# A change to a kernel

A Trainium2 kernel in raw Bass. Each change is traced through the code before it is run; then its result is given, and at the end why.

## The inputs

From the reference program:

~~~python
kernel_name = 'mk_prb_d1_jaxref_r4_89bd38'
~~~

The reference program's inputs, by name, type and shape:

~~~text
L0_attn_x: float32 [32, 512, 256]
L0_attn_Wq: float32 [256, 256]
L0_attn_bq: float32 [256]
L0_attn_Wk: float32 [256, 256]
L0_attn_bk: float32 [256]
L0_attn_Wv: float32 [256, 256]
L0_attn_bv: float32 [256]
L0_attn_Wo: float32 [256, 256]
L0_attn_bo: float32 [256]
L0_attn_token_positions: int32 [512]
L0_ffn_W_r: float32 [256, 256]
L0_ffn_W_k: float32 [256, 256]
L0_ffn_W_v: float32 [256, 256]
L0_ffn_mu_r: float32 [256]
L0_ffn_mu_k: float32 [256]
~~~

## The kernel

This version passes the check below. Parts that the changes do not touch are left out, as marked.

~~~python
from contextlib import ExitStack
import numpy as np
import concourse.bass as bass
from concourse import mybir
F32 = mybir.dt.float32
F32R = mybir.dt.float32r
BF16 = mybir.dt.bfloat16
ALU = mybir.AluOpType
ACT = mybir.ActivationFunctionType
B, S, D = 32, 512, 256
H, DK = 16, 16
P = 128
TT = S // P
DC = D // P
GH = 4
NG = H // GH
SLOTS = H // 2
LANE = 64
# ... lines 19 to 25 stand in the diff
VROW = DK + 1
LOADS = 16 * 6
TURNS = 12
EXPS = 12
EPS = 1e-5
NEG = -1e30
AT = {
    "load_x": 462, "stats0": 318, "stats1": 323, "stats2": 366, "stats3": 408, "aggr": 414, "rstd": 435, "center0": 554,
    "center1": 558, "center2": 577, "center3": 580, "T0": 538, "T1": 592, "read_T0": 619, "read_T1": 694, "low_T0": 476,
# ... lines 35 to 41 stand in the diff
    "F1": 1511, "F1+": 1529, "read_F0": 1452, "read_F1": 1454, "load_y": 1887, "y_bias": 1731, "y_gate": 2011,
    "gather0": 2880, "gather1": 3006, "recip": 3139, "spread": 3080, "spread_read": 3339, "normalize": 3252,
    "attn_hi": 3133, "attn_lo": 3239, "O0": 3247, "O0+": 3280, "O1": 3249, "O1+": 3331, "read_O0": 3364,
    "read_O1": 3370, "store": 3707,
}
MAX_AT = [
    [1281, 1434, 1461, 1530, 1549, 1559, 1602, 1607, 1635, 1654, 1714, 1721],
    [1739, 1751, 1761, 1778, 1815, 1817, 1818, 1826, 1833, 1843, 1846, 1866],
    [1877, 1907, 1918, 1968, 1998, 2002, 2014, 2025, 2036, 2045, 2083, 2096],
    [2105, 2114, 2139, 2141, 2194, 2195, 2213, 2244, 2251, 2273, 2296, 2301],
]
TURN_AT = [
    [1340, 1443, 1449, 1460, 1478, 1479, 1485, 1489, 1491, 1553, 1554, 1594],
    [1634, 1766, 1772, 1777, 1828, 1844, 1895, 1937, 1939, 1967, 2026, 2042],
    [2125, 2158, 2174, 2189, 2207, 2208, 2209, 2210, 2212, 2230, 2234, 2252],
    [2274, 2279, 2287, 2303, 2304, 2322, 2325, 2326, 2338, 2341, 2349, 2359],
]
M_AT = [[1773], [1991], [2124], [2511]]
# ... lines 60 to 65 stand in the diff
    [2270, 2293, 2352, 2373, 2419, 2489, 2521, 2529, 2555, 2560, 2607, 2612],
    [2671, 2672, 2684, 2691, 2751, 2758, 2766, 2777, 2779, 2786, 2799, 2803],
]
EXP_AT = [
    [1934, 1936, 1938, 1954, 1970, 1977, 1989, 2009, 2027, 2037, 2071, 2072],
    [2077, 2080, 2142, 2146, 2255, 2260, 2268, 2269, 2432, 2439, 2454, 2470],
    [2471, 2475, 2514, 2516, 2525, 2527, 2574, 2581, 2643, 2644, 2647, 2665],
    [2685, 2720, 2752, 2754, 2757, 2760, 2762, 2764, 2765, 2768, 2780, 2800],
]
# ... lines 75 to 81 stand in the diff
EXP_UNITS = [(kt, 2 * r + s, 1) for kt in (0, 1) for s in range(2) for r in range(2)]
EXP_UNITS += [(kt, 2 * r, 2) for kt in (2, 3) for r in range(2)]
# ... lines 84 to 86 left out
def batch_at(t, b, s):
    if t % SPAN != s:
        return None
    n = b - t // SPAN
    return n if 0 <= n < B else None
def parity_at(t, par):
    return (par + t // SPAN) % 2
def slots_of(g):
    return 4 * (g % 2) + 2 * (g // 2)
def past(count):
    return max(count, 0)
def latest(*names):
    return max(names, key=lambda name: AT[name + "+"] if name + "+" in AT else AT[name])
RING = sorted([(AT[u] % SPAN, i, u, None) for i, u in enumerate(UNITS)]
# ... lines 101 to 103 left out
    at = [i for i, (_, _, u, k) in enumerate(RING) if u == name and k == g][0]
# ... lines 105 to 115 left out
def layer_kernel(nc, x, wq, wk, wv, wo, wr, wf, wc, bq, bk, bv, bo, mu_r, mu_k, cos_t, sin_t, out):
    with ExitStack() as ctx:
# ... lines 118 to 121 left out
        def sem(name):
            return ctx.enter_context(nc.semaphore(name))
        max_ps = psum("max_ps", [P, MAX_BANKS, S])
# ... lines 125 to 129 left out
        weights = {}
        for name in ("q", "k", "v", "o", "r", "f", "c"):
            weights[name] = [sb(f"w{name}_{part}", [P, DC, D], F32R) for part in ("hi", "lo")]
        cos_sb, sin_sb = sb("cos_sb", [P, S]), sb("sin_sb", [P, S])
        ident = sb("ident", [P, P])
        causal = sb("causal", [P, S], BF16)
        bias_q, bias_k = sb("bias_q", [P, 2]), sb("bias_k", [P, 2])
        mur_sb, muk_sb = sb("mur_sb", [P, DC]), sb("muk_sb", [P, DC])
        rest_r, rest_k = sb("rest_r", [P, DC]), sb("rest_k", [P, DC])
        bo_sb = sb("bo_sb", [P, D])
        minus_half = sb("minus_half", [P, TT])
        q_stack = [sb(f"q_stack{i}", [P, SLOTS, S], F32R) for i in range(2)]
        k_stack = [sb(f"k_stack{i}", [P, SLOTS, S], F32R) for i in range(2)]
        p_first = sb("p_first", [P, GH, S])
        p_second = sb("p_second", [P, GH, S - P])
# ... lines 145 to 147 left out
        v_sb = sb("v_sb", [P, 2, TT * H * VROW + 32 - VROW])
# ... lines 149 to 152 left out
        av_sb = sb("av_sb", [P, 2, S])
        num = sb("num", [P, 2, S])
        sums = sb("sums", [P, 64])
# ... lines 156 to 164 stand in the diff
        mb_hi, mb_lo = sb("mb_hi", [P, DC, S], F32R), sb("mb_lo", [P, DC, S], F32R)
        ga_hi, ga_lo = sb("ga_hi", [P, DC, S], F32R), sb("ga_lo", [P, DC, S], F32R)
# ... lines 167 to 172 stand in the diff
        w_in, c_in = sem("w_in"), sem("c_in")
        w_hi, w_lo, consts, zeroed, ones, blank = (sem(n) for n in ("w_hi", "w_lo", "consts", "zeroed", "ones", "blank"))
        full = {u: sem(f"full_{u}") for u in UNITS + ("M",)}
        free = {u: sem(f"free_{u}") for u in UNITS + ("M",)}
        max_full, max_done = sem("max_full"), sem("max_done")
        exp_full, exp_done, masked = sem("exp_full"), sem("exp_done"), sem("masked")
# ... lines 179 to 185 stand in the diff
        ln_step, ln_aggr, ln_stats, ln_root, ln_rstd, xn_ready = (sem(n) for n in ("ln_step", "ln_aggr", "ln_stats", "ln_root", "ln_rstd", "xn_ready"))
        weighted, cleared = sem("weighted"), sem("cleared")
# ... lines 188 to 194 stand in the diff
        last_of_f, last_of_o = latest("F0", "F1"), latest("O0", "O1")
        def program(eng, batch):
            for b in range(B + LATE):
                batch(b, b % 2)
        def exp_view(u):
            kt, bank = EXP_UNITS[u][0], exp_ps[:, u % EXP_BANKS, :]
# ... lines 201 to 244 stand in the diff
                                sp.wait_ge(ready, NG * n + g + 1)
                                own = q_stack[parity_at(SEND_AT[g][i], par)]
                                sp.dma_start(lane_rows(own, TERM_ROWS + i, slots_of(g), 2), part[:, :].bitcast(F32)).then_inc(m_rows, 16)
# ... lines 248 to 270 stand in the diff
                        sp.dma_start(out_tiles[n], y[parity_at(AT["store"], par)][:, :, :]).then_inc(stored, 16)
# ... lines 272 to 290 stand in the diff
                    pe.wait_ge(free[before[0]], before[1])
            TERMS = ((0, 0), (0, 1), (1, 0))
            def features(bank, hi_lo, w, cols, c):
                for m, (i, j) in enumerate(TERMS):
                    last = nc.tensor.matmul(bank, weights[w][j][:, c, cols:cols + P], hi_lo[i][:, c, :],
                                            start=c == 0 and m == 0, stop=c == 1 and m == 2)
                return last
            def tokens(bank, hi_lo, w, a, k):
                for m, (c, i, j) in enumerate((c, i, j) for c in range(DC) for i, j in TERMS):
# ... lines 300 to 308 stand in the diff
                    c = int(name[1])
                    for a in range(TT):
                        last = nc.tensor.transpose(bank_of(name)[:, P * a:P * a + P], x_in[:, a, P * c:P * c + P], ident[:, :])
# ... lines 312 to 328 left out
            def half(name, k):
# ... lines 330 to 333 left out
                hi_lo, w = {"V": ((xa_hi, xa_lo), "v"), "R": ((mb_hi, mb_lo), "r"),
                            "F": ((ga_hi, ga_lo), "c"), "O": ((xa_hi, xa_lo), "o")}[name[0]]
                return tokens(bank_of(name), hi_lo, w, 2 * int(name[1]) + k, k)
            def score_max(n, par, g, t):
# ... lines 338 to 343 stand in the diff
                pe.wait_ge(max_done, past(turn - (MAX_BANKS - 1)))
                for a, qt in enumerate(tiles):
                    keys = max(2 * P, P * (qt + 1))
                    last = nc.tensor.matmul(max_ps[:, t % MAX_BANKS, 2 * P * a:2 * P * a + keys],
# ... lines 348 to 378 left out
            def batch(b, par):
                for s in STEPS:
                    for g in range(NG):
# ... lines 382 to 390 left out
                        if (n := batch_at(M_AT[g][0], b, s)) is not None:
                            claim(b, "M", g)
                            pe.wait_ge(max_done, TURNS * (NG * n + g + 1))
                            nc.tensor.transpose(bank_of("M", g)[0:GH * TT, 0:P], mx[:, g % 2, :], ident[:, :]).then_inc(full["M"], 1)
                    for name in UNITS:
                        if (n := batch_at(AT[name], b, s)) is not None:
# ... lines 397 to 419 stand in the diff
                act.wait_ge(exp_full, EXPS * group + u + 1)
                if u in (0, 4, 8, 10):
                    act.wait_ge(av_done, past(TT * (group - 1) + kt + 1))
# ... lines 423 to 425 left out
            def batch(b, par):
                for s in STEPS:
                    for g in range(NG):
                        for u, t in enumerate(EXP_AT[g]):
                            if (n := batch_at(t, b, s)) is not None:
                                exponentials(n, g, u)
# ... lines 432 to 437 stand in the diff
                            act.wait_ge(m_rows, past(32 * (NG * n + g)))
                            nc.scalar.activation(negm_hi[:, :], bank_of("M", g)[0:GH * TT, 0:P], ACT.Copy, scale=-1.0).then_inc(negm_ready, 1)
                    for a in range(TT):
                        if (n := batch_at(AT[f"center{a}"], b, s)) is not None:
                            if a == 0:
                                act.wait_ge(ln_rstd, n + 1)
                            nc.scalar.activation(x_in[:, a, :], x_in[:, a, :], ACT.Identity, scale=rstd[:, a:a + 1],
                                                 bias=shift[:, a:a + 1]).then_inc(xn_ready, 1)
                    for c in range(DC):
# ... lines 447 to 463 stand in the diff
                        if (n := batch_at(AT[name], b, s)) is not None:
# ... lines 465 to 470 stand in the diff
                                act.wait_ge(mixed_k, DC * (n + 1))
                            else:
                                act.wait_ge(free["T0"], n + 1)
# ... lines 474 to 476 left out
                            else:
                                act.wait_ge(full[last_of_r], past(n))
                            nc.scalar.activation(mb_hi[:, :, :], mix[:, :, :], ACT.Copy).then_inc(mix_hi, 1)
# ... lines 480 to 486 stand in the diff
                        act.wait_ge(free["K1"], n + 1)
                        nc.scalar.activation(relu_k[:, :, :], relu_k[:, :, :], ACT.Square).then_inc(ksq, 1)
                    if (n := batch_at(AT["ksq_hi"], b, s)) is not None:
# ... lines 490 to 492 left out
                    for k in range(2):
                        if (n := batch_at(AT[f"read_R{k}"], b, s)) is not None:
                            act.wait_ge(full[f"R{k}"], n + 1)
                            act.wait_ge(y_ready, past(n))
                            nc.scalar.activation(r_sb[:, 2 * k:2 * k + 2, :].rearrange("p a d -> p (a d)"),
                                                 bank_of(f"R{k}"), ACT.Tanh, scale=0.5).then_inc(free[f"R{k}"], 1)
                    if (n := batch_at(AT["attn_hi"], b, s)) is not None:
# ... lines 500 to 509 stand in the diff
                        for t, at in enumerate(TURN_AT[g]):
                            if (n := batch_at(at, b, s)) is not None:
                                group = NG * n + g
# ... lines 513 to 532 left out
                    if (n := batch_at(AT["aggr"], b, s)) is not None:
                        dve.wait_ge(ln_step, TT * (n + 1))
                        dve.wait_ge(ln_rstd, past(n))
                        for a in range(TT):
                            last = nc.vector.bn_aggr(mv[:, a, :], stats[:, a, :])
# ... lines 538 to 540 left out
                        nc.vector.tensor_scalar(veps[:, :], mv[:, :, 1], EPS, None, ALU.add).then_inc(ln_stats, 1)
                    for c in range(DC):
                        if (n := batch_at(AT[f"low_T{c}"], b, s)) is not None:
# ... lines 544 to 549 stand in the diff
                                                               ALU.mult, ALU.add).then_inc((mixed_k, free[f"T{c}"])[i], 1)
                    for i, (letter, bias) in enumerate((("Q", bias_q), ("K", bias_k))):
                        for h, half in enumerate("AB"):
                            if (n := batch_at(AT[f"rope_{letter}{half}"], b, s)) is not None:
                                dve.wait_ge(full[letter + half], n + 1)
                                if h == 0:
                                    dve.wait_ge(qk_hi, past(2 * n + i))
                                    dve.wait_ge(qk_lo, past(2 * n + i))
                                for dst, table in ((rot, cos_sb), (tmp, sin_sb)):
                                    last = nc.vector.scalar_tensor_tensor(dst[:, h, :], bank_of(letter + half), bias[:, h:h + 1],
                                                                          table[:, :], ALU.add, ALU.mult)
                                last.then_inc(free[letter + half], 1)
                    for k in range(2):
                        if (n := batch_at(AT[f"read_F{k}"], b, s)) is not None:
                            dve.wait_ge(full[f"F{k}"], n + 1)
                            dve.wait_ge(r_ready, n + 1)
# ... lines 566 to 598 stand in the diff
            nc.gpsimd.memset(ident[:, :], 0.0).then_inc(blank, 1)
            nc.gpsimd.memset(causal[:, :], 0.0).then_inc(blank, 1)
# ... lines 601 to 603 left out
            nc.gpsimd.affine_select(out=causal[:, S - P:S], in_=causal[:, S - P:S], compare_op=ALU.is_ge, fill=NEG,
                                    base=0, pattern=[[-1, P]], channel_multiplier=1).then_inc(consts, 1)
            nc.gpsimd.memset(minus_half[:, :], -0.5).then_inc(consts, 1)
            nc.gpsimd.memset(mx[:, :, :], 0.0).then_inc(consts, 1)
# ... lines 608 to 617 stand in the diff
                        for kt in range(TT):
                            if (n := batch_at(MASK_AT[g][kt], b, s)) is not None:
# ... lines 620 to 639 left out
                    for i, (letter, mix) in enumerate((("k", mix_k), ("r", mix_r))):
                        if (n := batch_at(AT[f"mix_{letter}_lo"], b, s)) is not None:
# ... lines 642 to 653 stand in the diff
                        nc.gpsimd.tensor_scalar(act_sb[:, :], act_sb[:, :], 0.5, 0.5, ALU.mult, ALU.add).then_inc(r_ready, 1)
# ... lines 655 to 660 stand in the diff
                        own = y[parity_at(AT["y_gate"], par)]
                        pool.wait_ge(y_biased, n + 1)
                        pool.wait_ge(free["F0"], n + 1)
                        pool.wait_ge(free["F1"], n + 1)
# ... lines 665 to 671 stand in the diff
    import concourse.bacc as _bacc
# ... lines 673 to 676 left out
    half, pair, head = _np.meshgrid(_np.arange(2), _np.arange(8), _np.arange(8), indexing="ij")
    even = ((half * 8 + head) * DK + 2 * pair).ravel()
    perm = _np.concatenate([even, even + 1])
    q, j, d, par = _np.meshgrid(_np.arange(2), _np.arange(4), _np.arange(DK), _np.arange(2), indexing="ij")
# ... lines 681 to 705 left out
~~~

## The check

Each version is built for the chip and then run in the instruction-level simulator with its race detector on. The run must end, and the outputs must be finite and agree with the reference within bounds. A version can fail by a data race, a semaphore race, a deadlock, NaN or inf, wrong values, a read of memory that it has not written, or a refusal by the build. The simulator fills memory that was never written with NaN and refuses most reads of bytes that still belong to an earlier tile.

## Change 1, to the kernel above

~~~diff
--- before.py
+++ after.py
@@ -19,7 +19,8 @@
 TERM_ROWS = 62
 ALL_ROWS = 64
 SPAN = 1024
-GATHER = 16 * 6
+GATHER = 16 * 4
+SUMS = 16 * 2
 UNIT_BANKS = 2
 EXP_BANKS = 2
 MAX_BANKS = 3
@@ -35,7 +36,7 @@
     "low_T1": 547, "mix_k0": 495, "mix_r0": 531, "mix_k1": 568, "mix_r1": 584, "mix_k_hi": 767, "mix_k_lo": 973,
     "mix_r_hi": 1103, "mix_r_lo": 1300, "QA": 728, "QA+": 736, "QB": 739, "QB+": 743, "KA": 808, "KA+": 827, "KB": 923,
     "KB+": 935, "rope_QA": 587, "rope_QB": 616, "rope_KA": 1074, "rope_KB": 1138, "rope_add_q": 911, "split_q": 821,
-    "split_q_lo": 966, "load_q": 981, "rope_add_k": 1006, "split_k": 1038, "split_k_lo": 1155, "load_k": 1315,
+    "split_q_lo": 966, "rope_add_k": 1006, "split_k": 1038, "split_k_lo": 1155,
     "V0": 792, "V0+": 803, "V1": 860, "V1+": 861, "read_V0": 906, "read_V1": 931, "K0": 949, "K0+": 964, "K1": 1019,
     "K1+": 1062, "read_K0": 1022, "read_K1": 1187, "square": 1411, "ksq_hi": 1444, "ksq_lo": 1416, "R0": 1290,
     "R0+": 1295, "R1": 1312, "R1+": 1324, "read_R0": 1453, "read_R1": 1469, "sigmoid": 1433, "F0": 1507, "F0+": 1508,
@@ -60,6 +61,7 @@
 HIGH_AT = [[1759], [2008], [2263], [2530]]
 LOW_AT = [[1701], [2183], [2306], [2465]]
 SEND_AT = [[1909, 1920], [2176, 2254], [2481, 2508], [2705, 2874]]
+LOAD_AT = [[825, 835, 845, 855, 873, 883], [1042, 1052, 1062, 1072, 1090, 1100]]
 EXP_PE_AT = [
     [1823, 1849, 1869, 1873, 1886, 1908, 1966, 1992, 2000, 2016, 2021, 2041],
     [2078, 2082, 2097, 2103, 2126, 2135, 2190, 2193, 2196, 2222, 2233, 2253],
@@ -75,7 +77,7 @@
 MASK_AT = [[2017, 2069, 2116, 2178], [2216, 2243, 2442, 2445], [2449, 2594, 2604, 2617], [2639, 2821, 2832, 2887]]
 AV_AT = [[1999, 2091, 2101, 2140], [2289, 2374, 2386, 2406], [2520, 2674, 2676, 2744], [2804, 2826, 2833, 2837]]
 COPY_AT = [[2461], [2517], [2769], [2814]]
-GROUP_TABLES = (MAX_AT, TURN_AT, M_AT, HIGH_AT, LOW_AT, SEND_AT, EXP_PE_AT, EXP_AT, MASK_AT, AV_AT, COPY_AT)
+GROUP_TABLES = (MAX_AT, TURN_AT, M_AT, HIGH_AT, LOW_AT, SEND_AT, LOAD_AT, EXP_PE_AT, EXP_AT, MASK_AT, AV_AT, COPY_AT)
 STEPS = sorted({t % SPAN for t in list(AT.values()) + [t for table in GROUP_TABLES for row in table for t in row]})
 UNITS = ("T0", "T1", "QA", "QB", "KA", "KB", "V0", "V1", "K0", "K1", "R0", "R1", "F0", "F1", "O0", "O1")
 LATE = max(max(AT.values()), max(t for table in GROUP_TABLES for row in table for t in row)) // SPAN
@@ -156,9 +158,9 @@
         rec = sb("rec", [P, 2, S])
         bv_rows = sums[:, 0:2]
         bv_wide = rec[:, :, 0:P]
-        rscratch = nc.dram_tensor("rscratch", (SLOTS, 2, S), F32, kind="Internal").ap()
+        nothing = num[0:16, 0, :]
+        rscratch = nc.dram_tensor("rscratch", (SLOTS, 2, 2 * S), F32, kind="Internal").ap()
         x_in = sb("x_in", [P, TT, D])
-        relu_k = x_in[:, :, :].rearrange("p a d -> p (a d)").rearrange("p (c t) -> p c t", c=DC)
         stats, mv = sb("stats", [P, TT, 6]), sb("mv", [P, TT, 2])
         veps, rstd, minus_mean, shift = (sb(n, [P, TT]) for n in ("veps", "rstd", "minus_mean", "shift"))
         xa_hi, xa_lo = sb("xa_hi", [P, DC, S], F32R), sb("xa_lo", [P, DC, S], F32R)
@@ -167,6 +169,7 @@
         act_sb = sb("act_sb", [P, DC * S])
         r_sb = act_sb[:, :].rearrange("p (a d) -> p a d", a=TT)
         mix_k, mix_r = sb("mix_k", [P, DC, S]), sb("mix_r", [P, DC, S])
+        relu_k = mix_k
         rot, tmp = sb("rot", [P, 2, S]), sb("tmp", [P, 2, S])
         parts = sb("parts", [P, 2, 2, S], F32R)
         y = [sb(f"y{i}", [P, TT, D]) for i in range(2)]
@@ -179,7 +182,7 @@
         av_done, av_copied = sem("av_done"), sem("av_copied")
         negm_ready, m_rows = sem("negm_ready"), sem("m_rows")
         q_loaded, k_loaded = sem("q_loaded"), sem("k_loaded")
-        gathered, recip_done, r_written, r_read = sem("gathered"), sem("recip_done"), sem("r_written"), sem("r_read")
+        gathered, summed, recip_done, r_written, r_read = sem("gathered"), sem("summed"), sem("recip_done"), sem("r_written"), sem("r_read")
         attn_ready, attn_hi, attn_lo = sem("attn_ready"), sem("attn_hi"), sem("attn_lo")
         stored = sem("stored")
         x_loaded, y_loaded, y_biased, y_ready = sem("x_loaded"), sem("y_loaded"), sem("y_biased"), sem("y_ready")
@@ -188,7 +191,7 @@
         xn_lo = sem("xn_lo")
         mixed_k, mix_hi, mix_lo = sem("mixed_k"), sem("mix_hi"), sem("mix_lo")
         rope_done, qk_hi, qk_lo = sem("rope_done"), sem("qk_hi"), sem("qk_lo")
-        bv_full, bo_ready = sem("bv_full"), sem("bo_ready")
+        bv_full, bo_ready, mu_in, shares = sem("bv_full"), sem("bo_ready"), sem("mu_in"), sem("shares")
         ksq, ksq_hi, ksq_lo, r_ready = sem("ksq"), sem("ksq_hi"), sem("ksq_lo"), sem("r_ready")
         last_of_x = latest("QA", "QB", "KA", "KB", "V0", "V1")
         last_of_r, last_of_k = latest("R0", "R1"), latest("K0", "K1")
@@ -201,44 +204,36 @@
             if kt < 2:
                 return bank[:, 0:S - P * kt].unsqueeze(1)
             return bank.rearrange("p (h t) -> p h t", h=2)
+        def rows_of(stack, r, slot, slots):
+            return stack[r:P:8, slot:slot + slots, :].rearrange("r h t -> r (h t)").bitcast(F32)
         block = ctx.enter_context(nc.Block())
         @block.sync
         def _(sp):
             x_tiles = x.rearrange("b (a p) d -> b p a d", p=P)
             out_tiles = out.rearrange("b (a p) d -> b p a d", p=P)
+            sp.dma_start(x_in[:, :, :], x_tiles[0]).then_inc(x_loaded, 16)
             for n, (name, w) in enumerate((("q", wq), ("k", wk), ("v", wv), ("o", wo), ("r", wr), ("f", wf), ("c", wc))):
                 raw = (p_first if n < 4 else p_second)[:, :, :].rearrange("p h t -> p (h t)")
                 sp.dma_start(raw[:, 512 * (n % 4):512 * (n % 4) + 512], w.rearrange("p c d -> p (c d)")).then_inc(w_in, 16)
-            for dst, src in ((cos_sb, cos_t), (sin_sb, sin_t), (bias_q, bq), (bias_k, bk), (mur_sb, mu_r), (muk_sb, mu_k)):
-                sp.dma_start(dst[:, :], src).then_inc(c_in, 16)
-            sp.dma_start(bo_sb[:, :], bo.unsqueeze(0).to_broadcast([P, D])).then_inc(c_in, 16)
-            for q in range(2):
-                for e in range(2):
-                    part = bv[P * q + LANE * e:P * q + LANE * e + LANE]
-                    sp.dma_start(bv_rows[LANE * q:LANE * q + LANE, e:e + 1], part.unsqueeze(1)).then_inc(c_in, 16)
-            def rows_of(stack, r, slot, slots):
-                return stack[r:P:8, slot:slot + slots, :].rearrange("r h t -> r (h t)").bitcast(F32)
             def lane_rows(stack, r, slot, slots):
                 return stack[r:P:LANE, slot:slot + slots, :].rearrange("r h t -> r (h t)").bitcast(F32)
-            def load_terms(stack, part, terms, loaded):
-                for term in terms:
-                    for ab in range(2):
-                        sp.dma_start(rows_of(stack, 2 * term + ab, 0, SLOTS), parts[:, part, ab, :].bitcast(F32)).then_inc(loaded, 16)
+            def prepare():
+                sp.wait_ge(consts, 6)
+                sp.wait_ge(w_in, 16 * 7)
+                for stack in k_stack + q_stack:
+                    for r in (6, 7):
+                        sp.dma_start(stack[r:P:8, :, :].bitcast(F32), nothing.unsqueeze(1).to_broadcast([16, SLOTS, S])).then_inc(zeroed, 16)
+                sp.wait_ge(zeroed, 16 * 8)
+                for stack in k_stack:
+                    for r in (TERM_ROWS, TERM_ROWS + 1):
+                        sp.dma_start(lane_rows(stack, r, 0, SLOTS), v_sb[0:SLOTS, 0, 0:S * 2]).then_inc(ones, 16)
+                sp.wait_ge(ones, 64)
             def batch(b, par):
                 for s in STEPS:
-                    if (n := batch_at(AT["load_x"], b, s)) is not None:
-                        sp.wait_ge(ksq_hi, past(n))
-                        sp.wait_ge(ksq_lo, past(n))
+                    if n := batch_at(AT["load_x"], b, s):
+                        sp.wait_ge(full["T0"], past(n))
+                        sp.wait_ge(full["T1"], past(n))
                         sp.dma_start(x_in[:, :, :], x_tiles[n]).then_inc(x_loaded, 16)
-                    for i, (name, stack, hi_terms, lo_terms, loaded) in enumerate((("load_q", q_stack, (0, 2), (1,), q_loaded),
-                                                                                   ("load_k", k_stack, (0, 1), (2,), k_loaded))):
-                        if (n := batch_at(AT[name], b, s)) is not None:
-                            own = stack[parity_at(AT[name], par)]
-                            sp.wait_ge(exp_full, past(EXPS * NG * (n - 1)))
-                            sp.wait_ge(qk_hi, 2 * n + i + 1)
-                            load_terms(own, 0, hi_terms, loaded)
-                            sp.wait_ge(qk_lo, 2 * n + i + 1)
-                            load_terms(own, 1, lo_terms, loaded)
                     for g in range(NG):
                         for i, (part, ready) in enumerate(((negm_hi, negm_ready), (negm_lo, free["M"]))):
                             if (n := batch_at(SEND_AT[g][i], b, s)) is not None:
@@ -248,23 +243,24 @@
                     for q in range(2):
                         if (n := batch_at(AT[f"gather{q}"], b, s)) is not None:
                             sp.wait_ge(av_copied, NG * n + 2 * q + 2)
-                            sp.wait_ge(attn_lo, past(n))
-                            sp.wait_ge(attn_hi, past(n))
-                            sp.wait_ge(r_written, past(16 * n))
+                            sp.wait_ge(r_written, past(32 * n))
+                            for r in range(2):
+                                first, at = 64 * r + 32 * q, 64 * r + 16
+                                sp.dma_start(sums[first:first + 32, :], av_sb[at:at + 33:32, :, :]).then_inc(summed, 16)
+                            sp.wait_ge(attn_ready, past(n))
                             for j in range(GH):
                                 first, at = 64 * (j // 2) + 32 * q + 16 * (j % 2), 32 * j
                                 sp.dma_start(num[first:first + 16, :, :], av_sb[at:at + 16, :, :]).then_inc(gathered, 16)
-                            for r in range(2):
-                                first, at = 64 * r + 32 * q, 64 * r + 16
-                                sp.dma_start(sums[first:first + 32, :], av_sb[at:at + 33:32, :, :]).then_inc(gathered, 16)
                     if (n := batch_at(AT["spread"], b, s)) is not None:
                         sp.wait_ge(recip_done, n + 1)
                         sp.wait_ge(r_read, past(16 * n))
-                        sp.dma_start(rscratch.rearrange("h e (a t) -> (h e a) t", a=8), sums[:, :]).then_inc(r_written, 16)
+                        for copy in range(2):
+                            sp.dma_start(rscratch[:, copy, :].rearrange("h (a t) -> h a t", t=64), sums[:, :]).then_inc(r_written, 16)
                     if (n := batch_at(AT["spread_read"], b, s)) is not None:
-                        sp.wait_ge(r_written, 16 * (n + 1))
-                        sp.wait_ge(attn_ready, past(n))
-                        sp.dma_start(rec[:, :, :], rscratch.unsqueeze(1).to_broadcast([SLOTS, DK, 2, S])).then_inc(r_read, 16)
+                        sp.wait_ge(r_written, 32 * (n + 1))
+                        sp.wait_ge(attn_hi, past(n))
+                        sp.wait_ge(attn_lo, past(n))
+                        sp.dma_start(rec[:, :, :], rscratch.rearrange("h c e -> (h c) e").unsqueeze(1).to_broadcast([2 * SLOTS, DK // 2, 2 * S])).then_inc(r_read, 16)
                     if (n := batch_at(AT["store"], b, s)) is not None:
                         sp.wait_ge(free["O0"], n + 1)
                         sp.wait_ge(free["O1"], n + 1)
@@ -272,19 +268,12 @@
                     if (n := batch_at(AT["load_y"], b, s)) is not None:
                         sp.wait_ge(stored, past(16 * (n - 1)))
                         sp.dma_start(y[parity_at(AT["load_y"], par)][:, :, :], x_tiles[n]).then_inc(y_loaded, 16)
-            sp.wait_ge(consts, 5)
-            sp.wait_ge(zeroed, 4)
-            for stack in k_stack:
-                for r in (TERM_ROWS, TERM_ROWS + 1):
-                    sp.dma_start(lane_rows(stack, r, 0, SLOTS), v_sb[0:SLOTS, 0, 0:S * 2]).then_inc(ones, 16)
-            sp.wait_ge(ones, 64)
+            prepare()
             program(sp, batch)
             sp.wait_ge(stored, 16 * B)
         @block.tensor
         def _(pe):
-            pe.wait_ge(consts, 5)
-            pe.wait_ge(w_hi, 7)
-            pe.wait_ge(w_lo, 7)
+            pe.wait_ge(consts, 6)
             def claim(b, name, g=None):
                 before = unit_before(b, name, g)
                 if before is not None:
@@ -300,9 +289,22 @@
                     last = nc.tensor.matmul(bank[:, D * k:D * k + D], hi_lo[i][:, c, P * a:P * a + P],
                                             weights[w][j][:, c, :], start=m == 0, stop=m == 5)
                 return last
+            def bias_of_values():
+                pe.wait_ge(w_in, 16 * 7)
+                pe.wait_ge(bv_full, 1)
+                for c in range(DC):
+                    last = nc.tensor.matmul(max_ps[:, 0, 0:D], bv_wide[:, c, :], p_first[:, 3, D * c:D * c + D],
+                                            start=c == 0, stop=c == DC - 1)
+                last.then_inc(bv_full, 1)
+            SPLIT = {"Q": 1, "KA": 2, "KB": 2, "V": 3, "O": 4, "R": 5, "K0": 6, "K1": 6, "F": 7}
             def unit(n, b, name):
                 claim(b, name)
                 kind = name[0]
+                if n == 0 and kind != "T":
+                    pe.wait_ge(w_hi, SPLIT[name if name in SPLIT else kind])
+                    pe.wait_ge(w_lo, SPLIT[name if name in SPLIT else kind])
+                if n == 0 and name == "QB":
+                    bias_of_values()
                 if kind == "T":
                     if name == "T0":
                         pe.wait_ge(xn_ready, TT * (n + 1))
@@ -338,6 +340,8 @@
                 turn = TURNS * (NG * n + g) + t
                 slot, tiles, r = slots_of(g) + t // 6, TURN_TILES[t % 6], t % 2
                 rows = slice(LANE * r, LANE * r + TERM_ROWS)
+                if n == 0 and g == 0 and t == 0:
+                    pe.wait_ge(ones, 64)
                 if g == 0 and t == 0:
                     pe.wait_ge(q_loaded, LOADS * (n + 1))
                     pe.wait_ge(k_loaded, LOADS * (n + 1))
@@ -397,23 +401,24 @@
                             unit(n, b, name)
                         if name + "+" in AT and batch_at(AT[name + "+"], b, s) is not None:
                             half(name, 1).then_inc(full[name], 1)
-            pe.wait_ge(bv_full, 1)
-            for c in range(DC):
-                last = nc.tensor.matmul(max_ps[:, 0, 0:D], bv_wide[:, c, :], p_first[:, 3, D * c:D * c + D],
-                                        start=c == 0, stop=c == DC - 1)
-            last.then_inc(bv_full, 1)
             program(pe, batch)
         @block.scalar
         def _(act):
-            for n, name in enumerate(("q", "k", "v", "o", "r", "f", "c")):
+            for dst, src in ((mur_sb, mu_r), (muk_sb, mu_k)):
+                nc.scalar.dma_start(dst[:, :], src).then_inc(mu_in, 16)
+            for dst, src in ((cos_sb, cos_t), (sin_sb, sin_t), (bias_q, bq), (bias_k, bk)):
+                nc.scalar.dma_start(dst[:, :], src).then_inc(c_in, 16)
+            nc.scalar.dma_start(bo_sb[:, :], bo.unsqueeze(0).to_broadcast([P, D])).then_inc(c_in, 16)
+            for q in range(2):
+                for e in range(2):
+                    part = bv[P * q + LANE * e:P * q + LANE * e + LANE]
+                    nc.scalar.dma_start(bv_rows[LANE * q:LANE * q + LANE, e:e + 1], part.unsqueeze(1)).then_inc(c_in, 16)
+            def weights_hi():
                 act.wait_ge(w_in, 16 * 7)
-                raw = (p_first if n < 4 else p_second)[:, :, :].rearrange("p h t -> p (h t)")
-                nc.scalar.activation(weights[name][0][:, :, :].rearrange("p c d -> p (c d)"),
-                                     raw[:, 512 * (n % 4):512 * (n % 4) + 512], ACT.Copy).then_inc(w_hi, 1)
-            act.wait_ge(w_lo, 7)
-            act.wait_ge(c_in, 16 * 11)
-            act.wait_ge(consts, 5)
-            act.wait_ge(bo_ready, 3)
+                for n, name in enumerate(("q", "k", "v", "o", "r", "f", "c")):
+                    raw = (p_first if n < 4 else p_second)[:, :, :].rearrange("p h t -> p (h t)")
+                    nc.scalar.activation(weights[name][0][:, :, :].rearrange("p c d -> p (c d)"),
+                                         raw[:, 512 * (n % 4):512 * (n % 4) + 512], ACT.Copy).then_inc(w_hi, 1)
             def exponentials(n, g, u):
                 kt, h0, heads = EXP_UNITS[u]
                 group = NG * n + g
@@ -432,6 +437,7 @@
                         if (n := batch_at(COPY_AT[g][0], b, s)) is not None:
                             act.wait_ge(av_done, TT * (NG * n + g + 1))
                             act.wait_ge(gathered, past(GATHER * (2 * n + g // 2)))
+                            act.wait_ge(summed, past(SUMS * (2 * n + g // 2)))
                             nc.scalar.activation(av_sb[:, g % 2, :], av_ps[:, :], ACT.Copy).then_inc(av_copied, 1)
                         if (n := batch_at(HIGH_AT[g][0], b, s)) is not None:
                             act.wait_ge(full["M"], NG * n + g + 1)
@@ -447,17 +453,22 @@
                         if (n := batch_at(AT[f"read_T{c}"], b, s)) is not None:
                             act.wait_ge(full[f"T{c}"], n + 1)
                             if c == 0:
+                                act.wait_ge(shares, 2)
                                 act.wait_ge(full[last_of_o], past(n - APART))
                                 act.wait_ge(cleared, 2 * (n + 1))
                             nc.scalar.activation(xa_hi[:, c, :], bank_of(f"T{c}"), ACT.Copy)
                             for mix, rest in ((mix_k, rest_k), (mix_r, rest_r)):
                                 nc.scalar.activation(mix[:, c, 1:S], bank_of(f"T{c}")[:, 0:S - 1], ACT.Copy,
                                                      scale=rest[:, c:c + 1]).then_inc(weighted, 1)
+                            if n == 0 and c == DC - 1:
+                                weights_hi()
                     for k in range(2):
                         if (n := batch_at(AT[f"read_V{k}"], b, s)) is not None:
                             own = v_rows(parity_at(AT[f"read_V{k}"], par))
                             act.wait_ge(full[f"V{k}"], n + 1)
                             act.wait_ge(av_done, past(TT * NG * (n - 1)))
+                            if n == 0:
+                                act.wait_ge(ones, 64)
                             nc.scalar.activation(own[:, 2 * H * k:2 * H * k + 2 * H, 0:DK],
                                                  bank_of(f"V{k}").rearrange("p (r d) -> p r d", d=DK), ACT.Copy).then_inc(free[f"V{k}"], 1)
                     for i, name in enumerate(("split_q", "split_k")):
@@ -465,6 +476,16 @@
                             act.wait_ge(rope_done, 2 * n + i + 1)
                             act.wait_ge((k_loaded, q_loaded)[i], past(LOADS * (n + i)))
                             nc.scalar.activation(parts[:, 0, :, :], rot[:, :, :], ACT.Copy).then_inc(qk_hi, 1)
+                    for i, (stack, terms, loaded) in enumerate(((q_stack, (0, 2, 1), q_loaded), (k_stack, (0, 1, 2), k_loaded))):
+                        for j, t in enumerate(LOAD_AT[i]):
+                            if (n := batch_at(t, b, s)) is not None:
+                                if j == 0:
+                                    act.wait_ge(exp_full, past(EXPS * NG * (n - 1)))
+                                    act.wait_ge(qk_hi, 2 * n + i + 1)
+                                if j == 4:
+                                    act.wait_ge(qk_lo, 2 * n + i + 1)
+                                nc.scalar.dma_start(rows_of(stack[parity_at(t, par)], 2 * terms[j // 2] + j % 2, 0, SLOTS),
+                                                    parts[:, j // 4, j % 2, :].bitcast(F32)).then_inc(loaded, 16)
                     for i, (name, mix) in enumerate((("mix_k_hi", mix_k), ("mix_r_hi", mix_r))):
                         if (n := batch_at(AT[name], b, s)) is not None:
                             if i == 0:
@@ -480,7 +501,7 @@
                     for c in range(DC):
                         if (n := batch_at(AT[f"read_K{c}"], b, s)) is not None:
                             act.wait_ge(full[f"K{c}"], n + 1)
-                            act.wait_ge(full["T1"], n + 1)
+                            act.wait_ge(mix_lo, 2 * n + 1)
                             nc.scalar.activation(relu_k[:, c, :], bank_of(f"K{c}"), ACT.Relu).then_inc(free[f"K{c}"], 1)
                     if (n := batch_at(AT["square"], b, s)) is not None:
                         act.wait_ge(free["K0"], n + 1)
@@ -500,10 +521,26 @@
                         act.wait_ge(attn_ready, n + 1)
                         m = n + APART + 1
                         act.wait_ge(full[last_of_x], min(m, B) if isinstance(n, int) else m)
-                        nc.scalar.activation(xa_hi[:, :, :], num[:, :, :], ACT.Copy).then_inc(attn_hi, 1)
+                        nc.scalar.activation(xa_hi[:, :, :], rec[:, :, :], ACT.Copy).then_inc(attn_hi, 1)
             program(act, batch)
         @block.vector
         def _(dve):
+            def weights_lo():
+                for n, name in enumerate(("q", "k", "v", "o", "r", "f", "c")):
+                    dve.wait_ge(w_hi, n + 1)
+                    raw = (p_first if n < 4 else p_second)[:, :, :].rearrange("p h t -> p (h t)")
+                    nc.vector.tensor_tensor(weights[name][1][:, :, :].rearrange("p c d -> p (c d)"),
+                                            raw[:, 512 * (n % 4):512 * (n % 4) + 512],
+                                            weights[name][0][:, :, :].rearrange("p c d -> p (c d)").bitcast(F32),
+                                            ALU.subtract).then_inc(w_lo, 1)
+                    if n == 0:
+                        dve.wait_ge(c_in, 16 * 9)
+                        dve.wait_ge(consts, 6)
+                        for c in range(DC):
+                            last = nc.vector.tensor_copy(bv_wide[:, c, :], bv_rows[:, c:c + 1].to_broadcast([P, P]))
+                        last.then_inc(bv_full, 1)
+                dve.wait_ge(bv_full, 2)
+                nc.vector.tensor_tensor(bo_sb[:, :], max_ps[:, 0, 0:D], bo_sb[:, :], ALU.add).then_inc(bo_ready, 1)
             def batch(b, par):
                 for s in STEPS:
                     for g in range(NG):
@@ -544,6 +581,8 @@
                             dve.wait_ge(weighted, 2 * DC * n + 2 * c + 2)
                             nc.vector.tensor_tensor(xa_lo[:, c, :], bank_of(f"T{c}"), xa_hi[:, c, :].bitcast(F32),
                                                     ALU.subtract).then_inc(xn_lo, 1)
+                            if n == 0 and c == DC - 1:
+                                weights_lo()
                         for i, (letter, mix, mu) in enumerate((("k", mix_k, muk_sb), ("r", mix_r, mur_sb))):
                             if (n := batch_at(AT[f"mix_{letter}{c}"], b, s)) is not None:
                                 nc.vector.scalar_tensor_tensor(mix[:, c, :], bank_of(f"T{c}"), mu[:, c:c + 1], mix[:, c, :],
@@ -566,33 +605,21 @@
                             part = r_sb[:, 2 * k:2 * k + 2, :].rearrange("p a d -> p (a d)")
                             nc.vector.tensor_tensor(part, part, bank_of(f"F{k}"), ALU.mult).then_inc(free[f"F{k}"], 1)
                     if (n := batch_at(AT["recip"], b, s)) is not None:
-                        dve.wait_ge(gathered, 2 * GATHER * (n + 1))
+                        dve.wait_ge(summed, 2 * SUMS * (n + 1))
                         nc.vector.reciprocal(sums[:, :], sums[:, :]).then_inc(recip_done, 1)
                     if (n := batch_at(AT["normalize"], b, s)) is not None:
+                        dve.wait_ge(gathered, 2 * GATHER * (n + 1))
                         dve.wait_ge(r_read, 16 * (n + 1))
-                        nc.vector.tensor_tensor(num[:, :, :], num[:, :, :], rec[:, :, :], ALU.mult).then_inc(attn_ready, 1)
+                        nc.vector.tensor_tensor(rec[:, :, :], num[:, :, :], rec[:, :, :], ALU.mult).then_inc(attn_ready, 1)
                     for k in range(2):
                         if (n := batch_at(AT[f"read_O{k}"], b, s)) is not None:
                             dve.wait_ge(full[f"O{k}"], n + 1)
                             dve.wait_ge(y_ready, n + 1)
                             part = y[parity_at(AT[f"read_O{k}"], par)][:, 2 * k:2 * k + 2, :].rearrange("p a d -> p (a d)")
                             nc.vector.tensor_tensor(part, bank_of(f"O{k}"), part, ALU.add).then_inc(free[f"O{k}"], 1)
-            for n, name in enumerate(("q", "k", "v", "o", "r", "f", "c")):
-                dve.wait_ge(w_hi, n + 1)
-                raw = (p_first if n < 4 else p_second)[:, :, :].rearrange("p h t -> p (h t)")
-                nc.vector.tensor_tensor(weights[name][1][:, :, :].rearrange("p c d -> p (c d)"),
-                                        raw[:, 512 * (n % 4):512 * (n % 4) + 512],
-                                        weights[name][0][:, :, :].rearrange("p c d -> p (c d)").bitcast(F32),
-                                        ALU.subtract).then_inc(w_lo, 1)
-            dve.wait_ge(c_in, 16 * 11)
-            dve.wait_ge(consts, 5)
+            dve.wait_ge(mu_in, 32)
             for rest, mu in ((rest_k, muk_sb), (rest_r, mur_sb)):
-                nc.vector.tensor_scalar(rest[:, :], mu[:, :], -1.0, 1.0, ALU.mult, ALU.add).then_inc(bo_ready, 1)
-            for c in range(DC):
-                last = nc.vector.tensor_copy(bv_wide[:, c, :], bv_rows[:, c:c + 1].to_broadcast([P, P]))
-            last.then_inc(bv_full, 1)
-            dve.wait_ge(bv_full, 2)
-            nc.vector.tensor_tensor(bo_sb[:, :], max_ps[:, 0, 0:D], bo_sb[:, :], ALU.add).then_inc(bo_ready, 1)
+                nc.vector.tensor_scalar(rest[:, :], mu[:, :], -1.0, 1.0, ALU.mult, ALU.add).then_inc(shares, 1)
             program(dve, batch)
         @block.gpsimd
         def _(pool):
@@ -608,10 +635,7 @@
             nc.gpsimd.memset(v_sb[:, :, :], 1.0).then_inc(consts, 1)
             nc.gpsimd.memset(mix_k[:, :, 0:1], 0.0).then_inc(cleared, 1)
             nc.gpsimd.memset(mix_r[:, :, 0:1], 0.0).then_inc(cleared, 1)
-            pool.wait_ge(c_in, 16 * 11)
-            pool.wait_ge(consts, 5)
-            for stack in k_stack + q_stack:
-                nc.gpsimd.memset(stack[:, :, :].bitcast(F32), 0.0).then_inc(zeroed, 1)
+            nc.gpsimd.memset(nothing, 0.0).then_inc(consts, 1)
             def batch(b, par):
                 for s in STEPS:
                     for g in range(NG):
@@ -642,12 +666,15 @@
                             pool.wait_ge(mix_hi, 2 * n + i + 1)
                             nc.gpsimd.tensor_tensor(mb_lo[:, :, :], mix[:, :, :], mb_hi[:, :, :].bitcast(F32),
                                                     ALU.subtract).then_inc(mix_lo, 1)
-                            pool.wait_ge(mix_lo, 2 * n + i + 1)
-                            nc.gpsimd.memset(mix[:, :, 0:1], 0.0).then_inc(cleared, 1)
+                            if i == 1:
+                                pool.wait_ge(mix_lo, 2 * n + 2)
+                                nc.gpsimd.memset(mix[:, :, 0:1], 0.0).then_inc(cleared, 1)
                     if (n := batch_at(AT["ksq_lo"], b, s)) is not None:
                         pool.wait_ge(ksq_hi, n + 1)
                         nc.gpsimd.tensor_tensor(ga_lo[:, :, :], relu_k[:, :, :], ga_hi[:, :, :].bitcast(F32),
                                                 ALU.subtract).then_inc(ksq_lo, 1)
+                        pool.wait_ge(ksq_lo, n + 1)
+                        nc.gpsimd.memset(mix_k[:, :, 0:1], 0.0).then_inc(cleared, 1)
                     if (n := batch_at(AT["sigmoid"], b, s)) is not None:
                         pool.wait_ge(free["R0"], n + 1)
                         pool.wait_ge(free["R1"], n + 1)
@@ -655,6 +682,8 @@
                     if (n := batch_at(AT["y_bias"], b, s)) is not None:
                         own = y[parity_at(AT["y_bias"], par)]
                         pool.wait_ge(y_loaded, 16 * (n + 1))
+                        if n == 0:
+                            pool.wait_ge(bo_ready, 1)
                         nc.gpsimd.tensor_tensor(own[:, :, :], own[:, :, :],
                                                 bo_sb[:, :].unsqueeze(1).to_broadcast([P, TT, D]), ALU.add).then_inc(y_biased, 1)
                     if (n := batch_at(AT["y_gate"], b, s)) is not None:
@@ -665,7 +694,7 @@
                         nc.gpsimd.tensor_tensor(own[:, :, :], own[:, :, :], r_sb[:, :, :], ALU.add).then_inc(y_ready, 1)
                     if (n := batch_at(AT["attn_lo"], b, s)) is not None:
                         pool.wait_ge(attn_hi, n + 1)
-                        nc.gpsimd.tensor_tensor(xa_lo[:, :, :], num[:, :, :], xa_hi[:, :, :].bitcast(F32), ALU.subtract).then_inc(attn_lo, 1)
+                        nc.gpsimd.tensor_tensor(xa_lo[:, :, :], rec[:, :, :], xa_hi[:, :, :].bitcast(F32), ALU.subtract).then_inc(attn_lo, 1)
             program(pool, batch)
 def kernel(**inputs):
     import numpy as _np
~~~

### Trace

1. The hunks, in order.
- Constants: `GATHER` becomes 64, `SUMS = 32` is new. `load_q` and `load_k` leave `AT`; `LOAD_AT` is added.
- Buffers: `nothing = num[0:16, 0, :]`, `rscratch` becomes (8, 2, 1024), and `relu_k` moves from `x_in` to `mix_k`. Semaphores `summed`, `mu_in` and `shares` are new.
- SP: x of batch 0 is loaded first. `prepare()` zeroes rows 6 and 7 mod 8 of the stacks by DMA. Stack loads leave for ACT. Sums and numerators are gathered on separate semaphores; `rscratch` is written twice.
- PE: start waits on `w_hi`/`w_lo` become per-unit waits; `bias_of_values` moves into unit `QB`.
- ACT: constant DMAs, `weights_hi` inside `read_T1`, stack loads; `attn_hi` reads `rec`.
- DVE: `weights_lo` inside `low_T1`; normalize writes `rec`.
- Pool: memset of `nothing`; the `mix_k` clear moves after `ksq_lo`; `y_bias` waits for `bo_ready`.

2. Stack rows. Terms fill rows `2 * term + ab` = 0..5 mod 8, so rows 6 and 7 mod 8 need zeros. Each of the 4 stacks has 2 DMAs, 8 × 16 = 128 = `16 * 8`. Source and destination are both [16, 8, 512]. Rows 62, 63, 126 and 127 of the k stacks get ones afterwards, and PE's `pe.wait_ge(ones, 64)` stands before the first score. `consts` gains one increment, `memset(nothing, 0.0)`, and the printed waits rise to 6. The zeros are ordered.

3. Gathers. Each `q` issues 2 sum DMAs (32) and 4 numerator DMAs (64). `recip` waits for 64(n+1) on `summed`, and normalize for 128(n+1) on `gathered`. COPY for g = 2 waits for 64(2n+1) and 32(2n+1), and gather1 cannot be in flight then, because it needs `av_copied` 4n+4. Do the old contents survive long enough? `num` is rewritten after `attn_ready` n, `sums` after `r_written` 32n, and `rec` after `attn_hi` and `attn_lo` n. Each last reader is covered.

4. `rscratch`. Row h, copy c holds 1024 values; `sums` row 16h + a fills a·64 onward, as the old order did. The read gives partition 16h + 8c + d the row (h, c), which is h = p // 16. The values match the old layout.

5. `relu_k = mix_k`. `read_K` waits for `mix_lo` ≥ 2n+1, which is Pool's last read of the k mix of batch n (973 comes before the r mix at 1300). Column 0 is cleared after `ksq_lo` n+1. `read_T0` of batch n waits for `cleared` 2(n+1): the 2 initial plus two per finished batch. Batch n−1's clear falls at residue 392, before `read_T0` at 619. The order holds. `load_x` for n ≥ 1 now needs only `full["T0"]` and `full["T1"]` at n, the last readers of `x_in`.

6. Removed start waits. ACT lost `act.wait_ge(w_lo, 7)`, and `p_first` is both weight staging and exponential output. Exponentials wait for `exp_full`; PE issues the first such scores at 1823, in round 1 at residue 799, after unit F0 at 483 of that round waited for `w_lo` 7. The staging reads are therefore ordered through PE. `mur_sb` is covered by `mu_in` 32 and `rest_k` by `shares` 2. `cos_sb` is covered by `c_in` 144, which `weights_lo` waits for before any rope.

7. The moved bias product. Is every wait in `weights_lo` met by something that does not itself need later DVE work? DVE in round 0 walks these steps: `low_T0` 476, `mix_k0` 495, `mix_r0` 531, `low_T1` 547, `mix_k1` 568, `mix_r1` 584, `rope_QA` 587. After `low_T1` it meets `if n == 0 and c == DC - 1: weights_lo()`. That raises `w_lo` to 7 and `bv_full` to 1, then stops at `dve.wait_ge(bv_full, 2)`. DVE is an in-order queue, so `mix_k1` and `mix_r1` wait behind it.

8. Who gives the second `bv_full`? Only `bias_of_values` on PE, called under `if n == 0 and name == "QB"`. `unit` begins with `claim(b, name)`, which runs `pe.wait_ge(free[before[0]], before[1])` before anything else. PE in round 0 reaches T0 538, T1 592, QA 728, QA+ 736, QB 739.

9. What does the `QB` claim wait for? The bodies of `unit_before` and `bank_of` are left out, but `UNIT_BANKS = 2` and `RING` sorts by residue: M2 76, O0 175, O1 177, R0 266, R1 288, M3 463, F0 483, F1 487, T0 538, T1 592, QA 728, QB 739. Two places back from QB is T1. Its release is `.then_inc((mixed_k, free[f"T{c}"])[i], 1)` with i = 1, c = 1, which is `mix_r1` at 584 on DVE. DVE has not issued it.

10. Could a different bank assignment avoid this? T0 and T1 fill the two banks by the ring's rule. If QB followed QA in one bank, the claim would need `free["QA"]`, raised by `rope_QA` at 587, also behind `weights_lo`. If QA took T1's bank, QA itself would stall on `free["T1"]`, and QB comes after QA on PE. Each reuse leads back to DVE behind the same wait.

11. Was the old order free of this? The bias product on PE and the bias sum on DVE both stood before `program`, so no claim lay between them. The change puts a claim before the PE half and puts the DVE half before the release. No other printed line raises `bv_full` or `free["T1"]`.

12. Remaining places, briefly. `max_ps` bank 0 is read by DVE before rope, and score 0 follows `q_loaded` and `k_loaded`, so that reuse would be ordered. ACT's `LOAD_AT` counts are 6 × 16 = 96 = `LOADS`, with hi parts at j < 4 and lo parts from j = 4 after `qk_lo`. `minus_half` has its reader in left-out lines and is not judged.

13. Weighing. Steps 2 to 6 close on printed waits. Steps 7 to 9 form a cycle in batch 0: DVE waits for `bv_full` 2, PE waits for `free["T1"]` 1 before producing it, and DVE raises `free["T1"]` only afterwards. It does not depend on timing and comes before any output. The forecast is a deadlock in round 0.

Verdict before the run: it deadlocks (chance of passing: 5 in 100).

### Result

The version failed with a data race.

~~~text
RaceCondition: Single-core race (core 0)
READ(minus_half) without proper synchronization with prior op WRITE(minus_half) which is Pool instruction #10, but this READ is only synchronized with Pool instructions through #6.
Prior Instruction I-30567 :  PL Memset out=[dt.float32@minus_half_set:[[4, 128], [1, 4]]] mode=Const constant=3204448256  update:S[consts]++1
Current Instruction I-30575 :  PL TensorTensor wait:S[xn_ready]>=0 out=[dt.float32@rstd_set:[[4, 128], [1, 4]]] in=[dt.float32@veps_set:[[4, 128], [1, 4]], dt.float32@minus_half_set:[[4, 128], [1, 4]]] op=AluOpType.pow  update:S[ln_root]++1
~~~

## Trying a fix

The message says that a TensorTensor reads minus_half while synchronized only through Pool #6, and Memset #10 wrote it. Pool lost pool.wait_ge(consts, 5), and program order alone does not make the write visible across its cores. The memset of nothing raises consts to 6, so one Pool wait for 6 before program covers every constant, causal included. The race also hides the cycle of steps 7 to 9: DVE waits for bv_full 2 before mix_r1 releases T1, which the QB claim likely needs. The bias sum must follow that release. Beside rope_QB, after full QB, it also follows rope_QA, so it is safe for either bank order, and it still precedes the Q and K loads that gate the first score.

~~~diff
--- before.py
+++ after.py
@@ -540,6 +540,4 @@
                             last = nc.vector.tensor_copy(bv_wide[:, c, :], bv_rows[:, c:c + 1].to_broadcast([P, P]))
                         last.then_inc(bv_full, 1)
-                dve.wait_ge(bv_full, 2)
-                nc.vector.tensor_tensor(bo_sb[:, :], max_ps[:, 0, 0:D], bo_sb[:, :], ALU.add).then_inc(bo_ready, 1)
             def batch(b, par):
                 for s in STEPS:
@@ -592,4 +590,7 @@
                             if (n := batch_at(AT[f"rope_{letter}{half}"], b, s)) is not None:
                                 dve.wait_ge(full[letter + half], n + 1)
+                                if n == 0 and letter + half == "QB":
+                                    dve.wait_ge(bv_full, 2)
+                                    nc.vector.tensor_tensor(bo_sb[:, :], max_ps[:, 0, 0:D], bo_sb[:, :], ALU.add).then_inc(bo_ready, 1)
                                 if h == 0:
                                     dve.wait_ge(qk_hi, past(2 * n + i))
@@ -637,4 +638,5 @@
             nc.gpsimd.memset(mix_r[:, :, 0:1], 0.0).then_inc(cleared, 1)
             nc.gpsimd.memset(nothing, 0.0).then_inc(consts, 1)
+            pool.wait_ge(consts, 6)
             def batch(b, par):
                 for s in STEPS:
~~~

Pool now waits for all six constant writes, none of which depends on another engine's batch work. DVE can finish mix_r1 and rope_QA before it needs the PE bias product, so the QB claim can pass. bo_ready still rises once, before y_bias needs it, and max_ps is read before the first score. The remaining risk is a fault in the many reused buffers or in left-out waits that the early race hid. Chance of passing: 76 in 100.

The patched version passed the check.

The run confirms that the patched version passes. It does not prove the hunk that moves the bias sum, which no run tested alone, and the patched version was not run on a chip. That hunk's need rests on a guess at left-out `unit_before`, as "likely needs" admits. "does not make the write visible across its cores" does not fit this pair: each core reads what it wrote. The patch orders the reported read after its write and takes away the inferred cycle; Pool gives up its free start into `batch`.

## Why change 1 failed

The rule, from the message, is that program order on Pool does not order a write before a read. Before the change, `pool.wait_ge(consts, 5)` ordered the setup writes that raise `consts` before everything in Pool's `batch`. No kept wait reaches the read in its place: in round 0 "rstd" is at 435, PE's first unit is T0 at 538, and DVE's wait on `consts` comes after 547.

The second fault, read from the code, is a wait placed before the release that its own signal needs. The queues are in order, so no timing frees it.

On a chip this pair is likely harmless (not run): both operands cover all 128 partitions, so each Q7 core reads what it wrote itself. The Trainium skill's GPSIMD page warns of partitions that a different core wrote, and says that a core starts its next instruction after finishing its share.

The trace in hindsight. Step 6 went wrong. Titled "Removed start waits", it covered ACT's `act.wait_ge(w_lo, 7)` and some constants, but never listed Pool's `pool.wait_ge(consts, 5)`. Step 2's "the printed waits rise to 6" hid this: Pool's and ACT's waits on `consts` were deleted, not raised. Step 12 then set `minus_half` aside because its reader is not printed. The reader's engine was not needed: by 435 in round 0 neither Pool, DVE nor ACT has passed any printed wait on `consts`, and PE computes nothing there.

Step 13 went wrong too. Its "Steps 2 to 6 close on printed waits" is false, since no printed wait orders the `minus_half` read. Its forecast also named the wrong first failure: even with the cycle of steps 7 to 9, "rstd" at 435 comes before `low_T1` at 547, so the race is met first.

That cycle is inferred from the printed lines, with the body of `unit_before` left out, and no run reached it. The patched version does not have it: `dve.wait_ge(bv_full, 2)` now stands in the `rope_QB` step, after `mix_r1` has released T1.

To carry over. When a change deletes a start-up wait, check on every engine, the writing Pool queue included, each constant that the wait covered and its first reader in round 0. A Pool memset followed by a Pool read of the same bytes still needs a semaphore wait that orders the two, or an explicit drain between them, to pass this checker.
